# A change to a kernel

A Trainium2 kernel in raw Bass for eight cores. Each change is traced through the code before it is run; then its result is given, and at the end why.

## The inputs

From the reference program:

~~~python
kernel_name = 'mk_rec_standalone_d1_rec_r8_6b3016'
~~~

The reference program's inputs, by name, type and shape, before any split over the cores:

~~~text
r_x: float32 [512, 40, 64]
L0_rec_Wq0: float32 [128, 64]
L0_rec_Wk0: float32 [128, 64]
L0_rec_Wv0: float32 [128, 64]
L0_rec_Wr0: float32 [128, 64]
L0_rec_lnw0: float32 [128]
L0_rec_lnb0: float32 [128]
L0_rec_Wq1: float32 [128, 128]
L0_rec_Wk1: float32 [128, 128]
L0_rec_Wv1: float32 [128, 128]
L0_rec_Wr1: float32 [128, 128]
L0_rec_lnw1: float32 [128]
L0_rec_lnb1: float32 [128]
L0_rec_Wq2: float32 [128, 128]
L0_rec_Wk2: float32 [128, 128]
L0_rec_Wv2: float32 [128, 128]
L0_rec_Wr2: float32 [128, 128]
L0_rec_lnw2: float32 [128]
L0_rec_lnb2: float32 [128]
L0_rec_Wf: float32 [1, 5120]
L0_rec_bf: float32 [1]
~~~

## The kernel

This version passes the check below. Parts that the changes do not touch are left out, as marked.

~~~python
import concourse.bass as bass
from concourse import mybir
from contextlib import ExitStack
CORES = 8
B, F, E0, D, H, HD, LAYERS = 512, 40, 64, 128, 2, 64, 3
SAMPLES = B // CORES
Q, K, V, R = range(4)
SPT = 3
P = SPT * F
ROWS = -(-SAMPLES // SPT)
TILES = 4
STREAM_TILES = [3, 4, 4, 4, 4, 3]
STREAMS = len(STREAM_TILES)
STREAM_START = [sum(STREAM_TILES[:s]) for s in range(STREAMS)]
assert sum(STREAM_TILES) == ROWS and max(STREAM_TILES) == TILES
SPG = SPT * TILES
TOK = TILES * P
TH = TILES * H
UNITS = STREAMS * LAYERS
LAYER_WEIGHTS = {0: 1, 2: 2}
SCORES_WEIGHTS = {1: 1, 3: 2}
READ_OUT_SLOT = 3
WIDE = 128
PAD = P - F
X_BUFS, PAD_BUFS, NORM_BUFS = 4, 2, 4
EPS = 1e-5
W_SCALE = 64.0
P_SCALE = 64.0
S_SCALE = 1.0 / HD ** 0.5 / W_SCALE
def build(nc, x, w0_qk, w0_vr, w12, ln, read_out, out):
    f32 = mybir.dt.float32
    f16 = mybir.dt.float16
    ALU = mybir.AluOpType
    ACT = mybir.ActivationFunctionType
    AX = mybir.AxisListType
    ctx = ExitStack()
    with ctx:
        def sb(name, shape, dt=f32):
            return ctx.enter_context(nc.sbuf_tensor(name, shape, dt))
        def pb(name, banks=1):
            return ctx.enter_context(nc.psum_tensor(name, [128, banks * 512], f32))
        def sem(name):
            return ctx.enter_context(nc.semaphore(name))
        ident = sb("ident", [128, 128])
        centred = sb("centred", [128, 128])
        minus_ident = sb("minus_ident", [128, 128], f16)
        in_sample = sb("in_sample", [P, SPT])
        minus_half = sb("minus_half", [P, TILES])
        warm = sb("warm", [128, 1])
        zeros = sb("zeros", [128, 512], f16)
        w0_qk_in = sb("w0_qk_in", [D, 2, 2 * E0])
        w0_vr_in = sb("w0_vr_in", [2 * E0, 2 * D])
        w12_in = sb("w12_in", [D, LAYERS - 1, 4, D])
        ln_in = sb("ln_in", [D, 2, LAYERS - 1])
        affine = sb("affine", [D, LAYERS - 1, D])
        w_qk = sb("w_qk", [D, 2, D])
# ... lines 57 to 62 left out
        wf_sum = sb("wf_sum", [P, 1])
# ... lines 64 to 66 left out
        neg_bf = sb("neg_bf", [P, 1])
        x_t = sb("x_t", [2 * E0, ROWS * P])
        x0 = sb("x0", [2 * E0, STREAMS, TOK + WIDE - P], f16)
        x_hi = sb("x_hi", [D, X_BUFS, TOK + WIDE - P], f16)
        x_lo = sb("x_lo", [D, X_BUFS, TOK + WIDE - P], f16)
        q_hi = sb("q_hi", [D, PAD_BUFS, PAD + SPG * P], f16)
        q_lo = sb("q_lo", [D, PAD_BUFS, PAD + SPG * P], f16)
        y_hi = sb("y_hi", [D, H, TOK], f16)
        y_lo = sb("y_lo", [D, H, TOK], f16)
        v_hi = sb("v_hi", [P, 2, TILES, D], f16)
        v_lo = sb("v_lo", [P, 2, TILES, D], f16)
        smax = sb("smax", [P, TH])
        shifted = sb("shifted", [P, TH, F])
        expd = sb("expd", [P, 2, TH, F])
        ssum = sb("ssum", [P, TH])
        rsum = sb("rsum", [P, TH])
        rsum_own = sb("rsum_own", [P, 2, TH, SPT])
        probs = sb("probs", [P, TH, SPT, F])
        pt_hi = sb("pt_hi", [P, 2, TH, WIDE], f16)
        pt_lo = sb("pt_lo", [P, 2, TH, WIDE], f16)
        o_sb = sb("o_sb", [P, 2, TILES, D])
        stats = sb("stats", [P, 2, TILES, 6])
        mean_var = sb("mean_var", [P, NORM_BUFS, TILES, 2])
        var_eps = sb("var_eps", [P, 2, TILES])
        neg_mean = sb("neg_mean", [P, 2, TILES])
        rstd = sb("rstd", [P, NORM_BUFS, TILES])
        normed = sb("normed", [P, STREAMS, TILES, D])
        weighed = sb("weighed", [P, 2, TILES, D])
        dot_terms = sb("dot_terms", [P, 2, TILES, D])
        dots = sb("dots", [P, ROWS])
        centred_dots = sb("centred_dots", [P, ROWS])
        neg_z = sb("neg_z", [P, ROWS])
        e_y = sb("e_y", [ROWS, SPT])
        d_y = sb("d_y", [ROWS, SPT])
        y_out = sb("y_out", [ROWS, SPT])
        y_ps = pb("y_ps", H)
        vr_ps = pb("vr_ps", 2)
        pt_ps = pb("pt_ps", 2)
        s_ps, xt_ps = pb("s_ps"), pb("xt_ps")
        w_ps = xt_ps
        def a_view(l):
            if l == 0:
                return vr_ps[:].rearrange("p (h c) -> p h c", h=H)[:, :, 0:D]
            return w_ps[:, 0:H * D].rearrange("p (h d) -> p h d", h=H)
# ... lines 111 to 118 left out
        masks_built = sem("masks_built")
# ... lines 120 to 135 left out
        wf_ready = sem("wf_ready")
# ... lines 137 to 149 left out
        rsum_done = sem("rsum_done")
        rsum_own_done = sem("rsum_own_done")
        probs_done = [sem("probs_a_done"), sem("probs_b_done")]
        pt_ready = [sem("pta_ready"), sem("ptb_ready")]
        pt_hi_copied = [sem("pta_hi_copied"), sem("ptb_hi_copied")]
        pt_lo_copied = sem("pt_lo_copied")
        vr_ready = sem("vr_ready")
        v_hi_copied = sem("v_hi_copied")
        v_lo_copied = sem("v_lo_copied")
        o_ready = sem("o_ready")
        relu_done = sem("relu_done")
        stats_done = sem("stats_done")
        mean_var_done = sem("mean_var_done")
        var_eps_done = sem("var_eps_done")
        neg_mean_done = sem("neg_mean_done")
        rstd_done = sem("rstd_done")
        normed_done = sem("normed_done")
        weighed_done = sem("weighed_done")
        dots_done = sem("dots_done")
        dve_dots_done = sem("dve_dots_done")
        centred_done = sem("centred_done")
        z_done = sem("z_done")
        logits_ready = sem("logits_ready")
# ... lines 173 to 177 left out
        def layer(k):
            return k // STREAMS
        def stream(k):
            return k % STREAMS
        def exists(k):
            return 0 <= k < UNITS
        def last_layer(k):
            return layer(k) == LAYERS - 1
        def tiles(k):
            return STREAM_TILES[stream(k)]
        def over_slots(slot):
            for k in range(-1, UNITS + 2):
                slot(k)
        def pe_subtracts(k):
            return 1 < k < STREAMS
        def loaded_once(k):
            return k < 3
        def at_once(k):
            return layer(k) > 0 and k < UNITS - 1
        def first_inputs(k):
            return [n for n in (2 * k + 2, 2 * k + 3) if 0 <= n < STREAMS]
        def to_normalise(k):
            return [n for n in (k - 3, k - 2) if exists(n) and (n < UNITS - 2) == (n == k - 3)]
        def dve_dots(k):
            return tiles(k) if k == UNITS - 1 else 2
        def to_sum(k):
            return [n for n in (k - 4,) if k < UNITS and exists(n) and last_layer(n)]
        def to_centre(k):
            return [n for n in (k - 4,) if k < UNITS and exists(n) and last_layer(n)]
        def x_lo_wait(engine, k):
            if layer(k) == 0:
                engine.wait_ge(x0_lo_copied, k + 1)
            else:
                engine.wait_ge(x_lo_copied, k - STREAMS + 1)
        def x_of(buf, k):
            return buf[:, k % (STREAMS if layer(k) == 0 else X_BUFS), :]
        def x_columns(buf, k):
            return x_of(buf, k)[:, 0:tiles(k) * P]
        def x_tile(buf, k, t):
            return x_of(buf, k)[:, t * P:t * P + WIDE]
        def q_columns(buf, k):
            n = tiles(k) * SPT
            return buf[:, k % PAD_BUFS, PAD:PAD + n * P].rearrange("p (n w) -> p n w", w=P)[:, :, 0:F]
        def q_window(buf, k, n):
            at = PAD + n * P - n % SPT * F
            return buf[:, k % PAD_BUFS, at:at + WIDE]
        def by_sample(ap, n):
            return ap.rearrange("p (n f) -> p n f", n=n)
        def pt_view(k):
            nt = tiles(k)
            return pt_ps[0:P, :].rearrange("p (h c) -> p h c", h=2)[:, :, 0:nt * P].rearrange("p h (a f) -> p h a f", f=P)
        def vr_banks(k):
            return y_ps if k == UNITS - 1 else vr_ps
        def vr_view(n, k):
            nt = tiles(k)
            return vr_banks(k)[0:P, :].rearrange("p (t n d) -> p t n d", n=2, d=D)[:, 0:nt, n, :]
        x_loads = ((0, 1), (1, 2), (2, 3), (3, 4), (4, STREAMS))
        def x_part(k):
            return slice(0, E0) if loaded_once(k) else slice(0, 2 * E0)
        @block.sync
        def _(sp):
            def load_x(i):
                first, end = x_loads[i]
                stop = STREAM_START[end] if end < STREAMS else ROWS
                cols = slice(STREAM_START[first] * P, stop * P)
                sp.dma_start(x_t[x_part(first), cols], x[x_part(first), cols]).then_inc(x_loaded[i], 16)
            def load_w12(l):
                sp.dma_start(w12_in[:, l - 1, :, :].rearrange("p n d -> p (n d)"),
                             w12[:, (l - 1) * 4 * D:l * 4 * D]).then_inc(w12_loaded[l - 1], 16)
# ... lines 247 to 260 left out
        def _(pool):
            pool.memset(ident[:], 0.0).then_inc(masks_set, 1)
            pool.memset(in_sample[:], P_SCALE).then_inc(masks_set, 1)
            pool.memset(minus_half[:], -0.5).then_inc(masks_built, 1)
            pool.wait_ge(masks_set, 2)
            pool.affine_select(out=ident[:], in_=ident[:], compare_op=ALU.not_equal, fill=1.0, base=0,
                               pattern=[[-1, 128]], channel_multiplier=1).then_inc(masks_built, 1)
            pool.affine_select(out=in_sample[:], in_=in_sample[:], compare_op=ALU.is_ge, fill=0.0, base=0,
                               pattern=[[-F, SPT]], channel_multiplier=1).then_inc(masks_set, 1)
            pool.wait_ge(masks_set, 3)
            pool.affine_select(out=in_sample[:], in_=in_sample[:], compare_op=ALU.is_ge, fill=0.0, base=F - 1,
                               pattern=[[F, SPT]], channel_multiplier=-1).then_inc(masks_built, 1)
            pool.wait_ge(masks_built, 3)
            pool.affine_select(out=centred[:], in_=ident[:], compare_op=ALU.is_ge, fill=-1.0, base=D - 2,
                               pattern=[[0, 128]], channel_multiplier=-1).then_inc(masks_built, 1)
            pool.tensor_scalar(minus_ident[:], ident[:], -1.0, None, ALU.mult).then_inc(masks_built, 1)
            pool.memset(x_hi[:], 1.0).then_inc(x_hi_padded, 1)
            def copy_x0_lo(k):
                if k == 3:
                    pool.wait_ge(affine_built, 2 * (LAYERS - 1))
                if k == 4:
                    pool.wait_ge(probs_done[1], 1)
                pool.wait_ge(x0_lo_copied, k)
                pool.wait_ge(x_hi_copied, k + 1)
                at = STREAM_START[k] * P
                own = x_columns(x0, k)[E0:]
                pool.tensor_tensor(own, x_t[E0:, at:at + tiles(k) * P], own, ALU.subtract).then_inc(x0_lo_copied, 1)
                pool.wait_ge(x0_lo_copied, k + 1)
            def affine_matrices():
                pool.wait_ge(ln_loaded, 16)
                pool.wait_ge(masks_built, 4)
                for l in range(LAYERS - 1):
                    pool.tensor_scalar(affine[:, l, 0:D - 1], centred[:, 0:D - 1], ln_in[:, 0, l:l + 1], None, ALU.mult)\
                        .then_inc(affine_built, 1)
                    pool.tensor_copy(affine[:, l, D - 1:D], ln_in[:, 1, l:l + 1]).then_inc(affine_built, 1)
            def read_out_weights():
                pool.wait_ge(read_out_loaded, 16)
                wf, lnw, lnb = (read_out_in[:, n * D:(n + 1) * D] for n in range(3))
                pool.tensor_tensor(wf_scaled[:], wf, lnw, ALU.mult).then_inc(wf_step, 1)
                pool.tensor_tensor(wf_bias[:], wf, lnb, ALU.mult).then_inc(wf_step, 1)
                pool.wait_ge(wf_step, 2)
                pool.tensor_scalar(neg_wf_bias[:], wf_bias[:], -1.0, None, ALU.mult).then_inc(wf_step, 1)
                pool.tensor_scalar(neg_bf[:], read_out_in[:, 3 * D:], -1.0, None, ALU.mult).then_inc(wf_step, 1)
            def own_inverses(k):
                th = tiles(k) * H
                pool.wait_ge(rsum_done, k + 1)
                pool.tensor_tensor(rsum_own[:, k % 2, 0:th, :],
                                   rsum[:, 0:th].rearrange("p (a b) -> p a b", b=1).to_broadcast([P, th, SPT]),
                                   in_sample[:].rearrange("p (a b) -> p a b", a=1).to_broadcast([P, th, SPT]),
                                   ALU.mult).then_inc(rsum_own_done, 1)
            def normalise(k):
                nt = tiles(k)
# ... lines 313 to 341 left out
            def slot(k):
                one = k - 1
                if k == -1:
                    affine_matrices()
                if k < 1:
                    for n in first_inputs(k):
                        if not loaded_once(n):
                            copy_x0_lo(n)
                if exists(one):
                    own_inverses(one)
                    pool.wait_ge(rsum_own_done, one + 1)
                    normalise(one)
                if k == 1:
                    for n in first_inputs(k):
                        copy_x0_lo(n)
                if k == READ_OUT_SLOT:
                    read_out_weights()
                for n in to_normalise(k):
                    if last_layer(n) and dve_dots(n) < tiles(n):
                        weigh(n)
                    inverse_deviation(n)
                    if not last_layer(n):
                        apply_norm(n)
            over_slots(slot)
        @block.scalar
        def _(act):
# ... lines 368 to 371 left out
            def copy_x_hi(k):
                cols = tiles(k) * P
                if layer(k) == 0:
                    act.wait_ge(x_loaded[[i for i, (a, b) in enumerate(x_loads) if a <= k < b][0]], 16)
                    at = STREAM_START[k] * P
                    parts = x_part(k)
                    act.activation(x_columns(x0, k)[parts], x_t[parts, at:at + cols], ACT.Copy).then_inc(x_hi_copied, 1)
                else:
                    act.wait_ge(x_hi_padded, 1)
                    act.wait_ge(x_lo_padded, 1)
                    act.wait_ge(xt_ready, k - STREAMS + 1)
                    act.activation(x_columns(x_hi, k)[0:D - 1], xt_ps[0:D - 1, 0:cols], ACT.Copy).then_inc(x_hi_copied, 1)
            def spread(k):
# ... lines 385 to 391 left out
                for buf, q in ((x0, q_hi),) if layer(k) == 0 else ((x_hi, q_hi), (x_lo, q_lo)):
                    ins = act.activation(q_columns(q, k), by_sample(x_columns(buf, k), tiles(k) * SPT), ACT.Copy)
                ins.then_inc(q_done, 1)
            def a_high(l):
                act.wait_ge(a_ready, H * (l + 1))
                act.activation(a_hi[:, l, :, :], a_view(l), ACT.Copy, scale=W_SCALE).then_inc(a_hi_done, 1)
            def vr_weights_high(l):
                source = w0_vr_in[:] if l == 0 else w_ps[:, 2 * D:4 * D]
                if l == 0:
                    act.wait_ge(w0_loaded[1], 16)
                else:
                    act.wait_ge(layer_weights_ready, l)
                act.activation(vr_hi[:, l, :], source, ACT.Copy, scale=W_SCALE).then_inc(vr_hi_done, 1)
            def copy_qk(l):
                act.wait_ge(layer_weights_ready, l)
                act.activation(w_qk[:].rearrange("p n d -> p (n d)"), w_ps[:, 0:2 * D], ACT.Copy).then_inc(qk_copied, 1)
            def copy_y_hi(k, h):
                cols = tiles(k) * P
                act.wait_ge(y_ready, H * k + h + 1)
                if exists(k - 1):
                    act.wait_ge(scores_ready, k)
                act.activation(y_hi[:, h, 0:cols], y_ps[:, h * 512:h * 512 + cols], ACT.Copy).then_inc(y_hi_copied, 1)
            def copy_y0_lo(k):
                cols = tiles(k) * P
                act.wait_ge(y_low_ready, sum(pe_subtracts(n) for n in range(k + 1)))
                act.activation(y_lo[:, 0, 0:cols], y_ps[:, 0:cols], ACT.Copy).then_inc(y_lo_copied, 1)
            def exp(k):
                th = tiles(k) * H
                act.wait_ge(shift_done, k + 1)
                if exists(k - 2):
                    for done in probs_done:
                        act.wait_ge(done, k - 1)
                act.activation(expd[:, k % 2, 0:th, :], shifted[:, 0:th, :], ACT.Exp, scale=S_SCALE).then_inc(exp_done, 1)
            def copy_v_hi(k):
                act.wait_ge(vr_ready, k + 1)
                act.activation(v_hi[:, k % 2, 0:tiles(k), :], vr_view(0, k), ACT.Copy, scale=1.0 / P_SCALE)\
                    .then_inc(v_hi_copied, 1)
            def copy_pt_hi(k, half):
                nt = tiles(k)
                act.wait_ge(pt_ready[half], k + 1)
                if k == 0:
                    act.wait_ge(pt_padded, 2)
                act.activation(pt_hi[:, k % 2, half * nt:(half + 1) * nt, 0:P],
                               pt_view(k)[:, half, :, :], ACT.Copy)\
                    .then_inc(pt_hi_copied[half], 1)
            def relu(k, half):
                nt = tiles(k)
                of = slice(0, 2) if half == 0 else slice(2, nt)
                act.wait_ge(o_ready, 2 * k + half + 1)
                if exists(k - 2) and half == 0:
                    if last_layer(k - 2):
                        act.wait_ge(weighed_done, stream(k - 2) + 1)
                        act.wait_ge(dve_dots_done, stream(k - 2) + 1)
                    else:
                        act.wait_ge(normed_done, k - 1)
                act.activation(o_sb[:, k % 2, of, :], vr_view(1, k)[:, of, :], ACT.Relu).then_inc(relu_done, 1)
            def norm_terms(k):
                nt = tiles(k)
                act.wait_ge(mean_var_done, k + 1)
                if exists(k - 2):
                    act.wait_ge(rstd_done, k - 1)
                act.activation(var_eps[:, k % 2, 0:nt], mean_var[:, k % NORM_BUFS, 0:nt, 1], ACT.Copy, bias=EPS * W_SCALE ** 2)\
                    .then_inc(var_eps_done, 1)
                if not last_layer(k):
                    if exists(k - 2):
                        act.wait_ge(normed_done, k - 1)
                    act.activation(neg_mean[:, k % 2, 0:nt], mean_var[:, k % NORM_BUFS, 0:nt, 0], ACT.Copy, scale=-1.0).then_inc(neg_mean_done, 1)
            def sum_weighed(k):
                act.wait_ge(weighed_done, stream(k) + 1)
                for t in range(dve_dots(k), tiles(k)):
                    row = STREAM_START[stream(k)] + t
                    ins = act.activation(weighed[:, k % 2, t, :], weighed[:, k % 2, t, :], ACT.Copy,
                                         accum_out=dots[:, row:row + 1])
                ins.then_inc(dots_done, 1)
            def slot(k):
                now, after, one, two = k, k + 1, k - 1, k - 2
                if k == -1:
                    copy_x_hi(0)
                    a_high(0)
                    spread(0)
                if exists(two) and k < UNITS:
                    copy_v_hi(two)
                if k - 1 in SCORES_WEIGHTS:
                    a_high(SCORES_WEIGHTS[k - 1])
                for n in to_sum(k):
                    sum_weighed(n)
                if k == 0:
                    vr_weights_high(0)
                if k - 1 in LAYER_WEIGHTS:
                    copy_qk(LAYER_WEIGHTS[k - 1])
                    vr_weights_high(LAYER_WEIGHTS[k - 1])
                if exists(after) and after > 0:
                    spread(after)
                if exists(after):
                    copy_y_hi(after, 0)
                    copy_y_hi(after, 1)
                if k == -1:
                    copy_x_hi(1)
                if k == 0:
                    copy_x_hi(2)
                if k < UNITS:
                    for n in to_normalise(k):
                        norm_terms(n)
                if exists(now):
                    exp(now)
                if k == 0:
                    copy_x_hi(3)
                if k == 1:
                    copy_x_hi(4)
                    copy_x_hi(5)
# ... lines 502 to 507 left out
                if exists(after) and pe_subtracts(after):
                    copy_y0_lo(after)
                if exists(k + 2) and layer(k + 2) > 0:
                    copy_x_hi(k + 2)
                if exists(one) and k < UNITS:
                    copy_pt_hi(one, 0)
                    copy_pt_hi(one, 1)
                if k == UNITS - 1:
                    copy_v_hi(one)
                    sum_weighed(k - 3)
                    copy_v_hi(now)
                if k == UNITS:
                    sum_weighed(k - 3)
                    norm_terms(k - 3)
                    relu(one, 0)
                    relu(one, 1)
                    norm_terms(two)
                if k == UNITS + 1:
                    sum_weighed(k - 3)
                    norm_terms(two)
            over_slots(slot)
            act.wait_ge(logits_ready, 1)
            act.wait_ge(wf_step, 4)
            act.activation(e_y[:], s_ps[0:ROWS, 0:SPT], ACT.Exp, scale=1.0 / P_SCALE, bias=neg_bf[0:ROWS, :]).then_inc(y_exp, 1)
        @block.vector
        def _(dve):
            dve.memset(warm[:], 0.0).then_inc(warm_set, 1)
            dve.memset(zeros[:], 0.0).then_inc(zeros_set, 1)
            for s in range(STREAMS):
                dve.memset(x0[:, s, STREAM_TILES[s] * P:STREAM_TILES[s] * P + WIDE - P], 0.0).then_inc(x0_padded, 1)
            for part in (pt_hi, pt_lo):
                dve.memset(part[:, :, :, P:], 0.0).then_inc(pt_padded, 1)
            dve.memset(q_hi[:], 0.0).then_inc(q_hi_zeroed, 1)
            dve.memset(x_lo[:], 0.0).then_inc(x_lo_padded, 1)
            def zero_q_lo(n):
                dve.memset(q_lo[:, n, :], 0.0).then_inc(q_lo_zeroed, 1)
            def copy_x0_lo(k):
                at = STREAM_START[k] * P
                dve.wait_ge(x_hi_copied, k + 1)
                hi, lo = x_columns(x0, k)[0:E0], x_columns(x0, k)[E0:]
                dve.tensor_tensor(lo, x_t[0:E0, at:at + tiles(k) * P], hi, ALU.subtract).then_inc(x0_lo_copied, 1)
            def copy_x_lo(k):
                cols = tiles(k) * P
                dve.wait_ge(x_hi_copied, k + 1)
                dve.tensor_tensor(x_columns(x_lo, k)[0:D - 1], xt_ps[0:D - 1, 0:cols],
                                  x_columns(x_hi, k)[0:D - 1], ALU.subtract).then_inc(x_lo_copied, 1)
            def a_low(l):
                dve.wait_ge(a_hi_done, l + 1)
                dve.scalar_tensor_tensor(a_lo[:, l, :, :], a_view(l), W_SCALE, a_hi[:, l, :, :], ALU.mult, ALU.subtract)\
                    .then_inc(a_lo_done, 1)
            def vr_weights_low(l):
                source = w0_vr_in[:] if l == 0 else w_ps[:, 2 * D:4 * D]
                dve.wait_ge(vr_hi_done, l + 1)
                dve.scalar_tensor_tensor(vr_lo[:, l, :], source, W_SCALE, vr_hi[:, l, :], ALU.mult, ALU.subtract)\
                    .then_inc(vr_lo_done, 1)
            def copy_y_lo(k, first, end):
                cols = tiles(k) * P
                dve.wait_ge(y_hi_copied, H * k + end)
                dve.tensor_tensor(y_lo[:, first:end, 0:cols],
                                  y_ps[:].rearrange("p (h c) -> p h c", h=H)[:, first:end, 0:cols],
                                  y_hi[:, first:end, 0:cols], ALU.subtract).then_inc(y_lo_copied, end - first)
            def maxima(k):
                th = tiles(k) * H
# ... lines 571 to 573 left out
            def shift(k):
# ... lines 575 to 577 left out
                dve.tensor_tensor(shifted[:, 0:th, :], scores,
                                  smax[:, 0:th].rearrange("p (a b) -> p a b", b=1).to_broadcast([P, th, F]),
                                  ALU.subtract).then_inc(shift_done, 1)
            def sum_exps(k):
                th = tiles(k) * H
                dve.wait_ge(exp_done, k + 1)
                dve.tensor_reduce(ssum[:, 0:th], expd[:, k % 2, 0:th, :], AX.X, ALU.add).then_inc(sum_done, 1)
            def invert_sums(k):
                th = tiles(k) * H
                dve.wait_ge(sum_done, k + 1)
                if exists(k - 1):
                    dve.wait_ge(rsum_own_done, k)
                dve.reciprocal(rsum[:, 0:th], ssum[:, 0:th]).then_inc(rsum_done, 1)
            def copy_v_lo(k):
                nt = tiles(k)
                dve.wait_ge(v_hi_copied, k + 1)
                dve.scalar_tensor_tensor(v_lo[:, k % 2, 0:nt, :], vr_view(0, k), 1.0 / P_SCALE, v_hi[:, k % 2, 0:nt, :],
                                         ALU.mult, ALU.subtract).then_inc(v_lo_copied, 1)
            def copy_pt_lo(k, first, end):
                nt = tiles(k)
                lo, hi = (part[:, k % 2, 0:2 * nt, 0:P].rearrange("p (h a) f -> p h a f", h=2)[:, first:end, :, :]
                          for part in (pt_lo, pt_hi))
                for half in range(first, end):
                    dve.wait_ge(pt_hi_copied[half], k + 1)
                dve.tensor_tensor(lo, pt_view(k)[:, first:end, :, :], hi, ALU.subtract).then_inc(pt_lo_copied, end - first)
            def statistics(k):
                nt = tiles(k)
                for t in range(nt):
                    dve.wait_ge(relu_done, 2 * k + t // 2 + 1)
                    ins = dve.bn_stats(stats[:, k % 2, t, :], o_sb[:, k % 2, t, :])
                ins.then_inc(stats_done, 1)
            def sum_dots(k):
                dve.wait_ge(wf_step, 4)
                for t in range(dve_dots(k)):
                    row = STREAM_START[stream(k)] + t
                    ins = dve.scalar_tensor_tensor(dot_terms[:, k % 2, t, :], o_sb[:, k % 2, t, :], 1.0, wf_scaled[:],
                                                   ALU.mult, ALU.mult, accum_out=dots[:, row:row + 1])
                ins.then_inc(dve_dots_done, 1)
            def moments(k):
                nt = tiles(k)
                dve.wait_ge(stats_done, k + 1)
                if exists(k - NORM_BUFS) and not last_layer(k - NORM_BUFS):
                    dve.wait_ge(normed_done, k - NORM_BUFS + 1)
                for t in range(nt):
                    ins = dve.bn_aggr(mean_var[:, k % NORM_BUFS, t, :], stats[:, k % 2, t, :])
                ins.then_inc(mean_var_done, 1)
            def read_out_sums():
                dve.wait_ge(wf_step, 4)
                dve.tensor_reduce(wf_sum[:], wf_scaled[:], AX.X, ALU.add).then_inc(wf_ready, 1)
                dve.tensor_reduce(neg_wfb_sum[:], neg_wf_bias[:], AX.X, ALU.add).then_inc(wf_ready, 1)
            def rows_of(k):
                first = STREAM_START[stream(k)]
                return slice(first, first + tiles(k))
            def centre_dots(k):
                nt, s, rows = tiles(k), stream(k), rows_of(k)
                dve.wait_ge(mean_var_done, k + 1)
                dve.wait_ge(dve_dots_done, s + 1)
                if dve_dots(k) < nt:
                    dve.wait_ge(dots_done, s + 1)
                dve.wait_ge(wf_ready, 2)
                dve.scalar_tensor_tensor(centred_dots[:, rows], mean_var[:, k % NORM_BUFS, 0:nt, 0], wf_sum[:], dots[:, rows],
                                         ALU.mult, ALU.subtract).then_inc(centred_done, 1)
            def scale_dots(k):
                nt, s, rows = tiles(k), stream(k), rows_of(k)
                dve.wait_ge(centred_done, s + 1)
                dve.wait_ge(rstd_done, k + 1)
                dve.tensor_tensor(neg_z[:, rows], centred_dots[:, rows], rstd[:, k % NORM_BUFS, 0:nt], ALU.mult).then_inc(z_done, 1)
            def slot(k):
                now, after, one, two = k, k + 1, k - 1, k - 2
                if k == -1:
                    copy_x0_lo(0)
                    a_low(0)
                if exists(two) and k < UNITS:
                    copy_v_lo(two)
                if k - 1 in LAYER_WEIGHTS:
                    vr_weights_low(LAYER_WEIGHTS[k - 1])
                if k - 1 in SCORES_WEIGHTS:
# ... lines 655 to 674 left out
                if k in (1, 2):
                    zero_q_lo(k - 1)
                if exists(now):
                    sum_exps(now)
                if now == UNITS - 1:
                    invert_sums(now)
                if k == UNITS:
                    copy_pt_lo(one, 0, 1)
                    copy_pt_lo(one, 1, 2)
                    moments(k - 3)
                    sum_dots(k - 3)
                if exists(two):
                    statistics(two)
                if k == UNITS:
                    moments(two)
                if exists(two) and last_layer(two) and k < UNITS - 1:
                    sum_dots(two)
                if exists(now) and exists(after):
                    invert_sums(now)
                if exists(k + 2) and layer(k + 2) > 0:
                    copy_x_lo(k + 2)
                if exists(one) and k < UNITS:
                    if at_once(one):
                        copy_pt_lo(one, 0, 2)
                    else:
                        copy_pt_lo(one, 0, 1)
                        copy_pt_lo(one, 1, 2)
                if k == UNITS - 1:
                    copy_v_lo(one)
                    copy_v_lo(now)
                if k == UNITS + 1:
                    centre_dots(k - 5)
                    centre_dots(k - 4)
                    moments(two)
                    scale_dots(k - 5)
                    scale_dots(k - 4)
                    sum_dots(k - 3)
                    sum_dots(two)
                    centre_dots(k - 3)
                    centre_dots(two)
                    scale_dots(k - 3)
                    scale_dots(two)
            over_slots(slot)
            dve.wait_ge(y_exp, 1)
            dve.tensor_scalar(d_y[:], e_y[:], 1.0, None, ALU.add).then_inc(head_step, 1)
            dve.wait_ge(head_step, 1)
            dve.reciprocal(y_out[:], d_y[:]).then_inc(out_ready, 1)
        @block.tensor
        def _(pe):
            def warm_up(products):
                pe.wait_ge(zeros_set, 1)
                for _ in range(products):
                    pe.matmul(pt_ps[:, 0:512], zeros[:, 0:128], zeros[:], start=True, stop=True)
# ... lines 728 to 733 left out
            def affine_weights(l):
                pe.wait_ge(w12_loaded[l - 1], 16)
                pe.wait_ge(affine_built, 2 * l)
                pe.wait_ge(a_lo_done, l)
                w = w12_in[:, l - 1, :, :]
                for n in (Q, K):
                    pe.matmul(w_ps[:, n * D:(n + 1) * D], w[:, n, :], affine[:, l - 1, :], start=True, stop=True)
                pe.matmul(w_ps[:, 2 * D:4 * D], affine[:, l - 1, :], w[:, V:R + 1, :].rearrange("p n d -> p (n d)"),
                          start=True, stop=True).then_inc(layer_weights_ready, 1)
            def scores_weights(l):
                pe.wait_ge(qk_copied, l)
# ... lines 745 to 758 left out
            def project_keys(k):
                cols = tiles(k) * P
                l = layer(k)
                if k == 0:
                    pe.wait_ge(a_hi_done, 1)
                elif k % STREAMS == 0:
                    pe.wait_ge(a_lo_done, l + 1)
                pe.wait_ge(x_hi_copied, k + 1)
                x_lo_wait(pe, k)
                if k == 0:
                    for h in range(H):
                        pe.matmul(y_ps[:, h * 512:h * 512 + cols], a_hi[:, l, h, :], x_columns(x0, k), start=True, stop=False)
                    pe.wait_ge(a_lo_done, 1)
                    for h in range(H):
                        pe.matmul(y_ps[:, h * 512:h * 512 + cols], a_lo[:, l, h, :], x_columns(x0, k),
                                  start=False, stop=True).then_inc(y_ready, 1)
                    return
                for h in range(H):
                    if l == 0:
                        parts = ((a_hi[:, l, h, :], x_columns(x0, k)), (a_lo[:, l, h, :], x_columns(x0, k)))
                    else:
                        hi, lo = a_hi[:, l, h, :], a_lo[:, l, h, :]
                        parts = ((hi, x_columns(x_hi, k)), (lo, x_columns(x_hi, k)), (hi, x_columns(x_lo, k)))
                    for m, (a, xs) in enumerate(parts):
                        ins = pe.matmul(y_ps[:, h * 512:h * 512 + cols], a, xs, start=(m == 0), stop=(m == len(parts) - 1))
                    ins.then_inc(y_ready, 1)
            def subtract_y_high(k, h):
                cols = tiles(k) * P
                if k == 2:
                    pe.wait_ge(masks_built, 5)
                pe.wait_ge(y_hi_copied, H * k + h + 1)
                pe.matmul(y_ps[:, h * 512:h * 512 + cols], minus_ident[:], y_hi[:, h, 0:cols], start=False, stop=True,
                          skip_group_check=True).then_inc(y_low_ready, 1)
            def project_values(k):
                l = layer(k)
                if k % STREAMS == 0:
                    pe.wait_ge(vr_lo_done, l + 1)
                if k == 0:
                    pe.wait_ge(x0_padded, STREAMS)
                for t in range(tiles(k)):
                    if k == UNITS - 1 and t == 0:
                        pe.wait_ge(y_lo_copied, H * UNITS)
                    elif exists(k - 1) and t % 2 == 0 and k < UNITS - 1:
                        pe.wait_ge(relu_done, 2 * (k - 1) + t // 2 + 1)
                    if l == 0:
                        xs = x_tile(x0, k, t)
                        parts = ((xs, vr_hi[:, l, :]), (xs, vr_lo[:, l, :]))
                    else:
                        hi, lo = x_tile(x_hi, k, t), x_tile(x_lo, k, t)
                        parts = ((hi, vr_hi[:, l, :]), (hi, vr_lo[:, l, :]), (lo, vr_hi[:, l, :]))
                    for m, (xs, w) in enumerate(parts):
                        ins = pe.matmul(vr_banks(k)[:, t * 2 * D:(t + 1) * 2 * D], xs, w, start=(t % 2 == 0 and m == 0),
                                        stop=(m == len(parts) - 1), skip_group_check=True)
                ins.then_inc(vr_ready, 1)
            def scores(k):
                pe.wait_ge(y_hi_copied, H * (k + 1))
                pe.wait_ge(y_lo_copied, H * (k + 1))
                pe.wait_ge(q_done, k + 1)
                if exists(k - 1):
                    pe.wait_ge(shift_done, k)
                for t in range(tiles(k)):
                    for s in range(SPT):
                        n = t * SPT + s
                        hi, lo = (y[:, :, n * F:(n + 1) * F] for y in (y_hi, y_lo))
                        if layer(k) == 0:
                            xs = q_window(q_hi, k, n)
                            parts = ((xs, hi), (xs, lo))
                        else:
                            x_h, x_l = q_window(q_hi, k, n), q_window(q_lo, k, n)
                            parts = ((x_h, hi), (x_h, lo), (x_l, hi))
                        for m, (xs, y) in enumerate(parts):
                            ins = pe.matmul(s_ps[:, t * H * F:(t + 1) * H * F], xs, y,
                                            start=(s == 0 and m == 0), stop=(s == SPT - 1 and m == len(parts) - 1))
                ins.then_inc(scores_ready, 1)
            def transpose_probs(k):
                nt = tiles(k)
                if k == 0:
                    pe.wait_ge(masks_built, 4)
                for half in range(2):
                    pe.wait_ge(probs_done[half], k + 1)
                    if exists(k - 1):
                        pe.wait_ge(pt_lo_copied, 2 * k)
                    for a in range(nt):
                        ins = pe.transpose(pt_view(k)[:, half, a, :],
                                           probs[:, half * TILES + a, :, :].rearrange("p s f -> p (s f)"), ident[0:P, 0:P])
                    ins.then_inc(pt_ready[half], 1)
            def attend(k):
                nt = tiles(k)
                pe.wait_ge(v_hi_copied, k + 1)
                pe.wait_ge(v_lo_copied, k + 1)
                for a in range(2 * nt):
                    if a % nt == 0:
                        pe.wait_ge(pt_hi_copied[a // nt], k + 1)
                        pe.wait_ge(pt_lo_copied, 2 * k + (2 if at_once(k) else a // nt + 1))
                    t, h = a // H, a % H
                    d = slice(h * HD, (h + 1) * HD)
                    at = t * 2 * D + D + h * HD
                    for p, v in ((pt_hi, v_hi), (pt_hi, v_lo), (pt_lo, v_hi)):
                        ins = pe.matmul(vr_banks(k)[:, at:at + HD], p[:, k % 2, a, :], v[:, k % 2, t, d], start=False, stop=True, skip_group_check=True)
                    if a in (2 * H - 1, 2 * nt - 1):
                        ins.then_inc(o_ready, 1)
            def slot(k):
                now, after, one, two = k, k + 1, k - 1, k - 2
                if k == -1:
                    warm_up(3)
                    first_scores_weights()
                    warm_up(2)
                if exists(now):
                    scores(now)
                if exists(after):
                    project_keys(after)
                if k == -1:
                    warm_up(3)
                if exists(two) and k != UNITS:
                    attend(two)
                if exists(after) and pe_subtracts(after):
                    subtract_y_high(after, 0)
                if k + 2 >= STREAMS and exists(k + 2):
                    transpose_input(k + 2)
                if exists(one):
                    transpose_probs(one)
                if k == UNITS:
                    attend(two)
                if exists(one) and one != UNITS - 1:
                    project_values(one)
                if k == UNITS - 1:
                    project_values(now)
                if k in LAYER_WEIGHTS:
                    affine_weights(LAYER_WEIGHTS[k])
                if k in SCORES_WEIGHTS:
                    scores_weights(SCORES_WEIGHTS[k])
            over_slots(slot)
            pe.wait_ge(wf_ready, 2)
            to = s_ps[0:ROWS, 0:SPT]
            pe.matmul(to, neg_wfb_sum[:].to_broadcast([P, ROWS]), in_sample[:], start=True, stop=False)
            pe.wait_ge(z_done, STREAMS)
            pe.matmul(to, neg_z[:], in_sample[:], start=False, stop=True).then_inc(logits_ready, 1)
_PRE = "L0_rec_"
def kernel(**inputs):
    import numpy as _np
    import concourse.bacc as _bacc
    from concourse import mybir as _mybir
    from concourse.bass_utils import run_bass_kernel_spmd as _run
    def of(name, l):
        return _np.asarray(inputs[f"{_PRE}{name}{l}"])
    starts = [SPT * r for r in range(ROWS - 1)] + [SAMPLES - SPT]
    samples = _np.concatenate([_np.arange(r, r + SPT) for r in starts])
    x = _np.asarray(inputs["r_x"]).reshape(CORES, SAMPLES, F, E0)[:, samples]
    x = x.reshape(CORES, ROWS * P, E0).transpose(0, 2, 1)
    last = LAYERS - 1
    wf = _np.asarray(inputs[_PRE + "Wf"]).reshape(F, D)
    rows = [_np.broadcast_to(a, (P, a.shape[-1])) for a in (of("lnw", last), of("lnb", last), _np.asarray(inputs[_PRE + "bf"]))]
    shared = {
        "w0_qk": _np.concatenate([of(n, 0) for n in ("Wq", "Wq", "Wk", "Wk")], axis=1),
        "w0_vr": _np.concatenate([_np.concatenate([of(n, 0).T for n in ("Wv", "Wr")], axis=1)] * 2, axis=0),
        "w12": _np.concatenate([of(n, l).T for l in range(1, LAYERS) for n in ("Wq", "Wk", "Wv", "Wr")], axis=1),
        "ln": _np.stack([of(n, l) for n in ("lnw", "lnb") for l in range(last)], axis=1),
        "read_out": _np.concatenate([_np.concatenate([wf] * SPT, axis=0)] + rows, axis=1),
    }
    per_core = [{"x": _np.concatenate([x[c]] * 2, axis=0), **shared} for c in range(CORES)]
    per_core = [{"in_" + n: _np.ascontiguousarray(a) for n, a in arrays.items()} for arrays in per_core]
    nc = _bacc.Bacc("TRN2", target_bir_lowering=False, num_devices=CORES)
    args = [nc.dram_tensor(n, a.shape, _mybir.dt.from_np(a.dtype), kind="ExternalInput").ap() for n, a in per_core[0].items()]
    out = nc.dram_tensor("out_y", (ROWS, SPT), _mybir.dt.float32, kind="ExternalOutput").ap()
    build(nc, *args, out)
    r = _run(nc, per_core, core_ids=list(range(CORES)))
    kept = SPT * (ROWS - 1)
    y = [_np.concatenate([core["out_y"][:-1].reshape(kept, 1), core["out_y"][-1, kept - SAMPLES:].reshape(-1, 1)])
         for core in r.results]
    return _np.concatenate(y, axis=0)
~~~

## The check

Each version is built for the chip and then run in the instruction-level simulator with its race detector on. The run must end, and the outputs must be finite and agree with the reference within bounds. A version can fail by a data race, a semaphore race, a deadlock, NaN or inf, wrong values, a read of memory that it has not written, or a refusal by the build. The simulator fills memory that was never written with NaN and refuses most reads of bytes that still belong to an earlier tile.

## Change 1, to the kernel above

~~~diff
--- before.py
+++ after.py
@@ -44,6 +44,7 @@
         ident = sb("ident", [128, 128])
         centred = sb("centred", [128, 128])
         minus_ident = sb("minus_ident", [128, 128], f16)
+        minus_scaled = sb("minus_scaled", [P, 128], f16)
         in_sample = sb("in_sample", [P, SPT])
         minus_half = sb("minus_half", [P, TILES])
         warm = sb("warm", [128, 1])
@@ -93,9 +94,9 @@
         normed = sb("normed", [P, STREAMS, TILES, D])
         weighed = sb("weighed", [P, 2, TILES, D])
         dot_terms = sb("dot_terms", [P, 2, TILES, D])
-        dots = sb("dots", [P, ROWS])
-        centred_dots = sb("centred_dots", [P, ROWS])
-        neg_z = sb("neg_z", [P, ROWS])
+        dots = sb("dots", [P, ROWS + 1])
+        centred_dots = sb("centred_dots", [P, ROWS + 1])
+        neg_z = sb("neg_z", [P, ROWS + 1])
         e_y = sb("e_y", [ROWS, SPT])
         d_y = sb("d_y", [ROWS, SPT])
         y_out = sb("y_out", [ROWS, SPT])
@@ -156,6 +157,9 @@
         vr_ready = sem("vr_ready")
         v_hi_copied = sem("v_hi_copied")
         v_lo_copied = sem("v_lo_copied")
+        v_low_ready = sem("v_low_ready")
+        end_v_lo_copied = sem("end_v_lo_copied")
+        dots_padded = sem("dots_padded")
         o_ready = sem("o_ready")
         relu_done = sem("relu_done")
         stats_done = sem("stats_done")
@@ -274,6 +278,7 @@
             pool.affine_select(out=centred[:], in_=ident[:], compare_op=ALU.is_ge, fill=-1.0, base=D - 2,
                                pattern=[[0, 128]], channel_multiplier=-1).then_inc(masks_built, 1)
             pool.tensor_scalar(minus_ident[:], ident[:], -1.0, None, ALU.mult).then_inc(masks_built, 1)
+            pool.tensor_scalar(minus_scaled[:], ident[0:P, :], -P_SCALE, None, ALU.mult).then_inc(masks_built, 1)
             pool.memset(x_hi[:], 1.0).then_inc(x_hi_padded, 1)
             def copy_x0_lo(k):
                 if k == 3:
@@ -423,9 +428,13 @@
                         act.wait_ge(done, k - 1)
                 act.activation(expd[:, k % 2, 0:th, :], shifted[:, 0:th, :], ACT.Exp, scale=S_SCALE).then_inc(exp_done, 1)
             def copy_v_hi(k):
-                act.wait_ge(vr_ready, k + 1)
+                act.wait_ge(vr_ready, {UNITS - 2: UNITS, UNITS - 1: UNITS - 1}.get(k, k + 1))
                 act.activation(v_hi[:, k % 2, 0:tiles(k), :], vr_view(0, k), ACT.Copy, scale=1.0 / P_SCALE)\
                     .then_inc(v_hi_copied, 1)
+            def copy_end_v_lo(k):
+                act.wait_ge(v_low_ready, UNITS - k)
+                act.activation(v_lo[:, k % 2, 0:tiles(k), :], vr_view(0, k), ACT.Copy, scale=1.0 / P_SCALE)\
+                    .then_inc(end_v_lo_copied, 1)
             def copy_pt_hi(k, half):
                 nt = tiles(k)
                 act.wait_ge(pt_ready[half], k + 1)
@@ -475,6 +484,8 @@
                     a_high(SCORES_WEIGHTS[k - 1])
                 for n in to_sum(k):
                     sum_weighed(n)
+                if k == UNITS - 1:
+                    copy_v_hi(now)
                 if k == 0:
                     vr_weights_high(0)
                 if k - 1 in LAYER_WEIGHTS:
@@ -489,6 +500,8 @@
                     copy_x_hi(1)
                 if k == 0:
                     copy_x_hi(2)
+                if k == UNITS - 1:
+                    copy_end_v_lo(now)
                 if k < UNITS:
                     for n in to_normalise(k):
                         norm_terms(n)
@@ -514,11 +527,11 @@
                     copy_pt_hi(one, 1)
                 if k == UNITS - 1:
                     copy_v_hi(one)
+                    copy_end_v_lo(one)
                     sum_weighed(k - 3)
-                    copy_v_hi(now)
+                    norm_terms(two)
                 if k == UNITS:
                     sum_weighed(k - 3)
-                    norm_terms(k - 3)
                     relu(one, 0)
                     relu(one, 1)
                     norm_terms(two)
@@ -538,6 +551,7 @@
             for part in (pt_hi, pt_lo):
                 dve.memset(part[:, :, :, P:], 0.0).then_inc(pt_padded, 1)
             dve.memset(q_hi[:], 0.0).then_inc(q_hi_zeroed, 1)
+            dve.memset(dots[:, ROWS:], 0.0).then_inc(dots_padded, 1)
             dve.memset(x_lo[:], 0.0).then_inc(x_lo_padded, 1)
             def zero_q_lo(n):
                 dve.memset(q_lo[:, n, :], 0.0).then_inc(q_lo_zeroed, 1)
@@ -642,6 +656,23 @@
                 dve.wait_ge(centred_done, s + 1)
                 dve.wait_ge(rstd_done, k + 1)
                 dve.tensor_tensor(neg_z[:, rows], centred_dots[:, rows], rstd[:, k % NORM_BUFS, 0:nt], ALU.mult).then_inc(z_done, 1)
+            def pair_of(k, ap):
+                first = STREAM_START[stream(k)]
+                return ap[:, first:first + 2 * TILES].rearrange("p (n t) -> p n t", n=2)
+            def centre_pair(k):
+                at, s = k % NORM_BUFS, stream(k)
+                dve.wait_ge(mean_var_done, k + 2)
+                dve.wait_ge(dve_dots_done, s + 2)
+                dve.wait_ge(dots_done, min(s + 2, STREAMS - 1))
+                dve.wait_ge(wf_ready, 2)
+                dve.wait_ge(dots_padded, 1)
+                dve.scalar_tensor_tensor(pair_of(k, centred_dots), mean_var[:, at:at + 2, :, 0], wf_sum[:], pair_of(k, dots),
+                                         ALU.mult, ALU.subtract).then_inc(centred_done, 2)
+            def scale_pair(k):
+                at, s = k % NORM_BUFS, stream(k)
+                dve.wait_ge(centred_done, s + 2)
+                dve.wait_ge(rstd_done, k + 2)
+                dve.tensor_tensor(pair_of(k, neg_z), pair_of(k, centred_dots), rstd[:, at:at + 2, :], ALU.mult).then_inc(z_done, 2)
             def slot(k):
                 now, after, one, two = k, k + 1, k - 1, k - 2
                 if k == -1:
@@ -681,8 +712,6 @@
                 if k == UNITS:
                     copy_pt_lo(one, 0, 1)
                     copy_pt_lo(one, 1, 2)
-                    moments(k - 3)
-                    sum_dots(k - 3)
                 if exists(two):
                     statistics(two)
                 if k == UNITS:
@@ -700,20 +729,16 @@
                         copy_pt_lo(one, 0, 1)
                         copy_pt_lo(one, 1, 2)
                 if k == UNITS - 1:
-                    copy_v_lo(one)
-                    copy_v_lo(now)
+                    moments(two)
+                    sum_dots(two)
                 if k == UNITS + 1:
-                    centre_dots(k - 5)
-                    centre_dots(k - 4)
                     moments(two)
-                    scale_dots(k - 5)
-                    scale_dots(k - 4)
                     sum_dots(k - 3)
                     sum_dots(two)
-                    centre_dots(k - 3)
-                    centre_dots(two)
-                    scale_dots(k - 3)
-                    scale_dots(two)
+                    centre_pair(k - 5)
+                    scale_pair(k - 5)
+                    centre_pair(k - 3)
+                    scale_pair(k - 3)
             over_slots(slot)
             dve.wait_ge(y_exp, 1)
             dve.tensor_scalar(d_y[:], e_y[:], 1.0, None, ALU.add).then_inc(head_step, 1)
@@ -810,6 +835,15 @@
                         ins = pe.matmul(vr_banks(k)[:, t * 2 * D:(t + 1) * 2 * D], xs, w, start=(t % 2 == 0 and m == 0),
                                         stop=(m == len(parts) - 1), skip_group_check=True)
                 ins.then_inc(vr_ready, 1)
+            def subtract_v_high(k):
+                nt = tiles(k)
+                pe.wait_ge(masks_built, 6)
+                pe.wait_ge(v_hi_copied, {UNITS - 2: UNITS, UNITS - 1: UNITS - 1}[k])
+                for t in range(0, nt, 2):
+                    end = min(t + 2, nt)
+                    to = vr_banks(k).rearrange("p (t n d) -> p t n d", n=2, d=D)[:, t:end, 0, :]
+                    ins = pe.matmul(to, minus_scaled[:], v_hi[:, k % 2, t:end, :], start=False, stop=True, skip_group_check=True)
+                ins.then_inc(v_low_ready, 1)
             def scores(k):
                 pe.wait_ge(y_hi_copied, H * (k + 1))
                 pe.wait_ge(y_lo_copied, H * (k + 1))
@@ -844,8 +878,11 @@
                     ins.then_inc(pt_ready[half], 1)
             def attend(k):
                 nt = tiles(k)
-                pe.wait_ge(v_hi_copied, k + 1)
-                pe.wait_ge(v_lo_copied, k + 1)
+                if k < UNITS - 2:
+                    pe.wait_ge(v_hi_copied, k + 1)
+                    pe.wait_ge(v_lo_copied, k + 1)
+                else:
+                    pe.wait_ge(end_v_lo_copied, UNITS - k)
                 for a in range(2 * nt):
                     if a % nt == 0:
                         pe.wait_ge(pt_hi_copied[a // nt], k + 1)
@@ -869,8 +906,12 @@
                     project_keys(after)
                 if k == -1:
                     warm_up(3)
+                if k == UNITS - 1:
+                    project_values(now)
                 if exists(two) and k != UNITS:
                     attend(two)
+                if k == UNITS - 1:
+                    subtract_v_high(now)
                 if exists(after) and pe_subtracts(after):
                     subtract_y_high(after, 0)
                 if k + 2 >= STREAMS and exists(k + 2):
@@ -882,7 +923,7 @@
                 if exists(one) and one != UNITS - 1:
                     project_values(one)
                 if k == UNITS - 1:
-                    project_values(now)
+                    subtract_v_high(one)
                 if k in LAYER_WEIGHTS:
                     affine_weights(LAYER_WEIGHTS[k])
                 if k in SCORES_WEIGHTS:
~~~

### Trace

1. The diff, in order.
- New SBUF `minus_scaled` [P,128] f16.
- `dots`, `centred_dots` and `neg_z` grow from 22 to 23 columns.
- New semaphores are `v_low_ready`, `end_v_lo_copied` and `dots_padded`.
- Pool gains one `tensor_scalar` that writes `minus_scaled` and increments `masks_built`.
- ACT: `copy_v_hi` gets remapped `vr_ready` thresholds. `copy_end_v_lo` is new and writes `v_lo`.
- ACT slot 17: `copy_v_hi(now)` moves up, `copy_end_v_lo(now)` follows it, `copy_end_v_lo(one)` is added, and `norm_terms(15)` moves here from slot 18.
- DVE: `dots` column 22 is memset; `centre_pair` and `scale_pair` are added. `moments(15)` and `sum_dots(15)` move from slot 18 to 17. The `copy_v_lo` calls for units 16 and 17 are dropped.
- PE: `subtract_v_high` is added and `attend` gets new waits for units 16 and 17. In slot 17 `project_values(now)` moves ahead of `attend(two)`, and two subtractions are inserted.

2. Constants. `ROWS` = 22, `STREAMS` = 6, `UNITS` = 18, P = 120. `STREAM_START` = 0, 3, 7, 11, 15, 19. Unit 15 is stream 3 (4 tiles), unit 16 is stream 4 (4 tiles) and unit 17 is stream 5 (3 tiles).

3. `minus_scaled`: is it counted and written before use? `masks_built` increments are minus_half, ident, in_sample, centred, minus_ident and minus_scaled, so 6. `pe.wait_ge(masks_built, 6)` therefore covers all of them. The source `ident` is ready behind `pool.wait_ge(masks_built, 3)`. In `subtract_v_high` the stationary operand is [120,128] and the moving operand is [120, up to 2, 128], both f16. The output is at most 2×128 strided columns in one bank, for example columns 0-127 and 256-383. That fits one bank and is legal.

4. `vr_ready` thresholds. PE in slot 17 now issues `project_values(17)`, then `attend(15)`, `subtract_v_high(17)`, `transpose_probs(16)`, `project_values(16)` and `subtract_v_high(16)`. Increment 17 of `vr_ready` belongs to unit 17 and increment 18 to unit 16. The map `{UNITS - 2: UNITS, UNITS - 1: UNITS - 1}` gives unit 16 the value 18 and unit 17 the value 17, which agrees. ACT issues `copy_v_hi` for 15, 17, 16, making `v_hi_copied` 16, 17, 18. The subtraction for 17 waits for 17 and that for 16 waits for 18. `v_low_ready` is 1 for unit 17 and 2 for unit 16, matching `UNITS - k`. The counts close.

5. Is `y_ps` free when `project_values(17)` comes early? Its first wait is `pe.wait_ge(y_lo_copied, H * UNITS)`, 36, so every y copy out of `y_ps` has finished. No `project_keys(18)` exists. Tiles 0 and 1 use bank 0 and tile 2 uses bank 1, each opened with `start=(t % 2 == 0 and m == 0)`. The Trainium skill's PSUM page says such a first matmul clears the bits of the whole bank over the quadrants written, so tile 1 overwrites cleanly, and later writes without start accumulate as intended.

6. Who still reads the SBUF that `copy_v_hi(17)` overwrites? Its target is `v_hi[:, k % 2, 0:tiles(k), :]`, and 17 % 2 = 1, so slot 1, tiles 0 to 2. The declaration is `v_hi = sb("v_hi", [P, 2, TILES, D], f16)`: two slots, so the previous occupant of slot 1 is unit 15, also 15 % 2 = 1.

The readers of unit 15 are two. On PE, `attend(15)` reads `v[:, k % 2, t, d]` with `v_hi` in slot 17. On DVE, `copy_v_lo(15)` reads `v_hi[:, k % 2, 0:nt, :]` at the start of its slot 17.

ACT in slot 17 runs `copy_v_hi(15)`, then `to_sum(17)`, which is `sum_weighed(13)`, then `copy_v_hi(17)`. The one wait of `copy_v_hi(17)` is `vr_ready` >= 17. That is met by the last matmul of `project_values(17)`. `sum_weighed(13)` waits only for `weighed_done` >= 2.

7. Does `vr_ready` = 17 imply that `attend(15)` is done? Before the change `project_values(17)` came after `attend(15)` on PE, and the skill's tensor engine page has matmuls completing in program order, so the increment covered the reads. Now the inserted lines `if k == UNITS - 1: project_values(now)` stand before `if exists(two) and k != UNITS: attend(two)`. The increment to 17 now stands before every matmul of `attend(15)` in PE order, so it covers none of them. `attend(15)` itself only waits for `v_hi_copied` >= 16, `v_lo_copied` >= 16 and the pt copies, none of which holds ACT back.

Could another ACT wait order them? `copy_v_hi(17)` has no wait on `o_ready`, and `relu(15)` is not among the calls printed before it in the slot. The left-out ACT lines of `slot` fall after it. So the write of `v_hi[:,1,0:3]` and the 24 attend reads of those tiles (out of 32 `v_hi` reads over 8 heads times `v_hi` twice for all four tiles) are ordered by nothing.

8. Correction to the count in step 7: `attend(15)` has 8 values of `a` and three matmuls each, two of which read `v_hi`. That is 16 reads, 12 of them in tiles 0 to 2. The finding does not change.

9. The DVE reader: `copy_v_lo(15)` waits for `v_hi_copied` >= 16 and then reads slot 1. `attend(15)` waits for its `v_lo_copied`, but `copy_v_hi(17)` waits for neither. This is a second unordered pair on the same bytes.

10. `v_lo` slot 1: `copy_end_v_lo(17)` waits for `v_low_ready` >= 1, incremented by `subtract_v_high(17)`, which follows `attend(15)` in PE order. This one is ordered. Slot 0 for unit 16 likewise: `project_values(16)` comes after `attend(14)` of slot 16.

11. Pairs on DVE. `centre_pair(14)` takes columns 7 to 14 and norm slots 2:4; `centre_pair(16)` takes 15 to 22 and slots 0:2. Column 22 of `dots` is memset and awaited. Tile 3 of slot 1 holds unit 13's finite `mean_var`; the `rstd` writer is left out. `z_done` reaches 1+1+2+2 = 6, the awaited `STREAMS`. `dots_done` reaches 5, matching `min(s + 2, STREAMS - 1)`.

12. Deadlock. `copy_end_v_lo(17)` on ACT needs `attend(15)`, whose pt copies lie in slot 16. `project_values(16)` needs `relu(15)`; its call is left out, but `copy_v_hi(16)`, which waits for that projection, comes last in the slot. `norm_terms(15)` needs `moments(15)`, now in DVE slot 17. No cycle shows in the printed lines.

13. Weighing. Counts, shapes and pair arithmetic hold. The first fault is the write of `v_hi` slot 1 by ACT for unit 17, released before PE's `attend(15)` reads and DVE's `copy_v_lo(15)` read of the same bytes. The missing order holds on every schedule, whereas wrong values depend on timing. The forecast is a data race reported on `v_hi`.

Verdict before the run: it fails with a data race (chance of passing: 4 in 100).

### Result

The version was refused by the build.

~~~text
AssertionError: matmul output partition dimension mismatch: expected 23 (lhsT free dimension), but got 22
  line 964, in kernel: build(nc, *args, out)
  line 747, in build: @block.tensor
  line 936, in _: pe.matmul(to, neg_z[:], in_sample[:], start=False, stop=True).then_inc(logits_ready, 1)
~~~

## Trying a fix

The message says that a matmul's output has 22 partitions where the free dimension of lhsT asks for 23. Line 936 is `pe.matmul(to, neg_z[:], in_sample[:], start=False, stop=True)`. Its output `to` is `s_ps[0:ROWS, 0:SPT]`, with `ROWS` = 22, while the change declared `neg_z` as `[P, ROWS + 1]`. The extra column only pads `scale_pair(16)`, which writes columns 15 to 22. The read-out must take `neg_z[:, 0:ROWS]`; the other operand, broadcast to `ROWS`, already fits. Behind the refusal stands the fault of steps 6 to 9: `copy_v_hi(17)` can overwrite slot 1 of `v_hi` under `attend(15)` and `copy_v_lo(15)`. A wait for `attend(15)` would undo the earlier copy, so the repair gives both value buffers three slots.

~~~diff
--- before.py
+++ after.py
@@ -75,6 +75,6 @@
         y_hi = sb("y_hi", [D, H, TOK], f16)
         y_lo = sb("y_lo", [D, H, TOK], f16)
-        v_hi = sb("v_hi", [P, 2, TILES, D], f16)
-        v_lo = sb("v_lo", [P, 2, TILES, D], f16)
+        v_hi = sb("v_hi", [P, 3, TILES, D], f16)
+        v_lo = sb("v_lo", [P, 3, TILES, D], f16)
         smax = sb("smax", [P, TH])
         shifted = sb("shifted", [P, TH, F])
@@ -430,9 +430,9 @@
             def copy_v_hi(k):
                 act.wait_ge(vr_ready, {UNITS - 2: UNITS, UNITS - 1: UNITS - 1}.get(k, k + 1))
-                act.activation(v_hi[:, k % 2, 0:tiles(k), :], vr_view(0, k), ACT.Copy, scale=1.0 / P_SCALE)\
+                act.activation(v_hi[:, k % 3, 0:tiles(k), :], vr_view(0, k), ACT.Copy, scale=1.0 / P_SCALE)\
                     .then_inc(v_hi_copied, 1)
             def copy_end_v_lo(k):
                 act.wait_ge(v_low_ready, UNITS - k)
-                act.activation(v_lo[:, k % 2, 0:tiles(k), :], vr_view(0, k), ACT.Copy, scale=1.0 / P_SCALE)\
+                act.activation(v_lo[:, k % 3, 0:tiles(k), :], vr_view(0, k), ACT.Copy, scale=1.0 / P_SCALE)\
                     .then_inc(end_v_lo_copied, 1)
             def copy_pt_hi(k, half):
@@ -606,5 +606,5 @@
                 nt = tiles(k)
                 dve.wait_ge(v_hi_copied, k + 1)
-                dve.scalar_tensor_tensor(v_lo[:, k % 2, 0:nt, :], vr_view(0, k), 1.0 / P_SCALE, v_hi[:, k % 2, 0:nt, :],
+                dve.scalar_tensor_tensor(v_lo[:, k % 3, 0:nt, :], vr_view(0, k), 1.0 / P_SCALE, v_hi[:, k % 3, 0:nt, :],
                                          ALU.mult, ALU.subtract).then_inc(v_lo_copied, 1)
             def copy_pt_lo(k, first, end):
@@ -843,5 +843,5 @@
                     end = min(t + 2, nt)
                     to = vr_banks(k).rearrange("p (t n d) -> p t n d", n=2, d=D)[:, t:end, 0, :]
-                    ins = pe.matmul(to, minus_scaled[:], v_hi[:, k % 2, t:end, :], start=False, stop=True, skip_group_check=True)
+                    ins = pe.matmul(to, minus_scaled[:], v_hi[:, k % 3, t:end, :], start=False, stop=True, skip_group_check=True)
                 ins.then_inc(v_low_ready, 1)
             def scores(k):
@@ -892,5 +892,5 @@
                     at = t * 2 * D + D + h * HD
                     for p, v in ((pt_hi, v_hi), (pt_hi, v_lo), (pt_lo, v_hi)):
-                        ins = pe.matmul(vr_banks(k)[:, at:at + HD], p[:, k % 2, a, :], v[:, k % 2, t, d], start=False, stop=True, skip_group_check=True)
+                        ins = pe.matmul(vr_banks(k)[:, at:at + HD], p[:, k % 2, a, :], v[:, k % 3, t, d], start=False, stop=True, skip_group_check=True)
                     if a in (2 * H - 1, 2 * nt - 1):
                         ins.then_inc(o_ready, 1)
@@ -934,5 +934,5 @@
             pe.matmul(to, neg_wfb_sum[:].to_broadcast([P, ROWS]), in_sample[:], start=True, stop=False)
             pe.wait_ge(z_done, STREAMS)
-            pe.matmul(to, neg_z[:], in_sample[:], start=False, stop=True).then_inc(logits_ready, 1)
+            pe.matmul(to, neg_z[:, 0:ROWS], in_sample[:], start=False, stop=True).then_inc(logits_ready, 1)
 _PRE = "L0_rec_"
 def kernel(**inputs):
~~~

The sliced operand has 22 columns, as the output has partitions. Units 15, 16 and 17 now use value slots 0, 1 and 2. Slot 2 last held unit 14, whose `attend(14)` precedes `project_values(17)` in PE order, so the wait for `vr_ready` at 17 covers its reads. The two buffers grow by 1024 bytes per partition each, which the printed tensors leave room for. A left-out user of either buffer, or a wait on a left-out line, remains the main risk. Chance of passing: 84 in 100.

The patched version passed the check.

The run confirms that `neg_z[:, 0:ROWS]` and the three value slots together build and pass; the patched version was not run on a chip. The slice cures the refusal and keeps the whole change. The slots cost 2048 bytes more per partition and add no wait. No run tested them alone, so the overlap on `v_hi` rests on the reading of the code. A third slot for `v_hi` alone would also do there, since step 10 finds `v_lo` ordered.

## Why change 1 failed

The rule comes from the build's assertion: outside `perf_mode=DoubleRow`, a matmul's output must have as many partitions as lhsT has free elements. The Trainium skill's page on the tensor engine agrees in substance, since a matmul computes `lhsT.T @ rhs`. Before the change the same call was legal because `neg_z` was `[P, ROWS]`.

On a chip. The build refuses this version, so no program exists and nothing reaches a chip.

The trace in hindsight. Step 11 stopped short. It followed the widened buffers through `centre_pair` and `scale_pair` and found "`z_done` reaches 1+1+2+2 = 6, the awaited `STREAMS`", yet never visited the consumer behind that wait, the matmul that reads `neg_z[:]`. Step 13's "Counts, shapes and pair arithmetic hold" is false for that reason.

The race in steps 6 to 9 was never reported by a run, because a build refusal comes before any race report. Step 13 was therefore also wrong to call it the first fault. The patched version removes that overlap, since 17 % 3 = 2 and 15 % 3 = 0, but its run tested the slots and the slice together.

Step 3 checked the form of the subtraction's output but not `vr_banks(k).rearrange`, called without the `[:]` used elsewhere. The build had gone past that call, since `over_slots(slot)` precedes the matmul at which it stopped, and the patched version passes with it. Step 12 says that `copy_v_hi(16)` comes last in the slot, but `copy_end_v_lo(one)`, `sum_weighed(k - 3)` and `norm_terms(two)` follow it; this does not bear on the refusal.

To carry over. When a change widens a buffer for padding, find every whole-buffer use such as `neg_z[:]` and compare its new shape with the other operands, including readers that the diff does not touch. For a matmul, set lhsT's free size against the output's partitions.
